# A change to a kernel

A Trainium2 kernel in raw Bass. Each change is traced through the code before it is run; then its result is given, and at the end why.

## The inputs

From the reference program:

~~~python
kernel_name = 'mk_adaln_d1_jaxref_r4_5ee368'
~~~

The reference program's inputs, by name, type and shape:

~~~text
L0_attn_x: float32 [4, 512, 512]
L0_attn_wq: float32 [512, 3072]
L0_attn_wkv_a: float32 [512, 192]
L0_attn_wkv_b: float32 [128, 4096]
L0_attn_wo: float32 [2048, 512]
L0_ffn_wa: float32 [512, 16]
L0_ffn_rg: float32 [16, 512, 256]
L0_ffn_rgb: float32 [16, 256]
L0_ffn_rw1: float32 [16, 512, 256]
L0_ffn_rb1: float32 [16, 256]
L0_ffn_rw2: float32 [16, 256, 512]
L0_ffn_rb2: float32 [16, 512]
L0_ffn_sg: float32 [2, 512, 256]
L0_ffn_sgb: float32 [2, 256]
L0_ffn_sw1: float32 [2, 512, 256]
L0_ffn_sb1: float32 [2, 256]
L0_ffn_sw2: float32 [2, 256, 512]
L0_ffn_sb2: float32 [2, 512]
L0_c: float32 [4, 512]
L0_wmod: float32 [512, 3072]
~~~

## The kernel

This version passes the check below. Parts that the changes do not touch are left out, as marked.

~~~python
from contextlib import ExitStack
import numpy as np
import concourse.bass as bass
from concourse import mybir
ALU = mybir.AluOpType
ACT = mybir.ActivationFunctionType
AX = mybir.AxisListType
F32 = mybir.dt.float32
F32R = mybir.dt.float32r
BF16 = mybir.dt.bfloat16
I32 = mybir.dt.int32
U32 = mybir.dt.uint32
B, S, D = 4, 512, 512
H, NOPE, ROPE, VD, LORA = 16, 128, 64, 128, 128
E, SH, F = 16, 2, 256
P = 128
DC = D // P
# ... lines 18 to 24 left out
HALF = ROPE // 2
# ... lines 26 to 31 left out
    def __init__(self, eng, sem, base=0):
        self.eng, self.sem, self.base, self.n = eng, sem, base, 0
# ... lines 34 to 39 left out
class Kernel:
    def __init__(self, nc, ctx, ins, out):
# ... lines 42 to 51 left out
        self.qpe_d = d("qpe_d", [B, H * HALF // P, P, P // HALF, S], F32)
# ... lines 53 to 60 left out
        self.ident = self.sb("ident", [P, P], F32)
    def sb(self, name, shape, dt, ctx=None):
        return (ctx or self.ctx).enter_context(self.nc.sbuf_tensor(name, shape, dt))
    def ps(self, name, shape, dt, ctx):
        return ctx.enter_context(self.nc.psum_tensor(name, shape, dt))
    def sem(self, name):
        self.sems.append(self.nc.alloc_semaphore(name=name))
        return self.sems[-1]
# ... lines 69 to 73 left out
def split3(nc, out, pairs):
    last = None
    for n, (sh, sl, mh, ml) in enumerate(pairs):
# ... lines 77 to 80 left out
class Front:
    def __init__(self, K, ctx):
# ... lines 83 to 90 left out
        self.csT = sb("f_csT", [P, DC, B], F32)
        self.x_in, self.t_in = [K.sem("p_x_in0"), K.sem("p_x_in1")], K.sem("p_t_in")
        self.pch, self.dch, self.step_v = K.sem("p_pch"), K.sem("p_dch"), K.sem("p_step_v")
        self.var_ok, self.rstd_ok, self.x_n = K.sem("p_var_ok"), K.sem("p_rstd_ok"), K.sem("p_x_n")
# ... lines 95 to 107 left out
    def norm(self, nc, dve, b, x):
        dve.wait_ge(self.rstd_ok, b + 1)
        for t in range(TB):
            m = nc.vector.tensor_scalar(x[:, t], x[:, t], self.mv[:, t, 0:1], self.rs[:, t:t + 1], ALU.subtract, ALU.mult)
        m.then_inc(self.x_n, 1)
# ... lines 113 to 115 left out
class Batch:
# ... lines 117 to 129 left out
        self.K = K
# ... lines 131 to 133 left out
    def load_q(self, sp, g, u):
        sp.dma_start(self.qpe[:, u].bitcast(F32), self.K.qpe_d.rearrange("b g (h r) k n -> (b g h) (r k) n", r=HALF)[bass.ds(g, 1)]
                     .rearrange("a p n -> p (a n)")).then_inc(self.q_in[u], 16)
    def raw(self, sp, b, e, q, shared):
        g_, w_, d_ = ("sg", "sw1", "sw2") if shared else ("rg", "rw1", "rw2")
        one = bass.ds(e, 1)
        row = slice(q * P, (q + 1) * P)
        f_, o = slice(q // 2 * P, (q // 2 + 1) * P), q % 2 * (D // 2)
        ins = self.K.ins
        for n, src in enumerate((ins["L0_ffn_" + g_][one, row, :], ins["L0_ffn_" + w_][one, row, :],
# ... lines 144 to 151 left out
    def latents_stored(self, eng):
        eng.wait_ge(self.out_k, 16 * (P // HALF + 1) * B)
        eng.wait_ge(self.out_c, 16 * B)
class Weights:
    def __init__(self, K, ctx):
        sb = lambda n, s, d: K.sb(n, s, d, ctx)
        self.spare = sb("w_spare", [P, DC, 2, S], F32)
        self.hl = sb("w_hl", [P, 2, 2, D], F32R)
        self.ml = sb("w_ml", [P, 2, 2, D], F32R)
        self.wq = sb("w_wq", [P, 2, DC, P], F32)
        self.wo = sb("w_wo", [P, 2, D], F32)
        self.wkv = sb("w_wkv", [P, 2, KVD], F32)
        self.wqT = sb("w_wqT", [P, D], F32)
        self.kvT = sb("w_kvT", [P, KVD], F32)
        self.wm = sb("w_wm", [P, 2, DC, D], F32)
        self.mrow = sb("w_mrow", [B, 2, D], F32)
        self.msgn = sb("w_msgn", [B, D], F32)
def stage_front(K, N, X, A, W, modcol):
    nc = K.nc
    NQ = H * ROPE
    NC = LORA + ROPE
    GH = P // HALF
    NG = H // GH
    KST = 16 * (GH + 1)
    FEW = B - 1
    assert NG == TB == DC == 4 and ROPE + ROPE == P and 1 + FEW * (NG + 1) == H
    batch = lambda f: (f + 1) % B
    head_l = lambda b: 1 + b * (NG + 1)
    head_g = lambda b, g: head_l(b) + 1 + g
    MODS = {(0, 1): 2, (0, 3): 3}
    CHUNKS = {0: [0], 1: [1], 2: [2, 3], 3: []}
    with ExitStack() as ctx:
        sb = lambda n, s, d: K.sb(n, s, d, ctx)
        wpe = sb("p_wpe", [P, DC, 2, NG, 2, P], F32R)
        wc = sb("p_wc", [P, DC, 2, 2 * P], F32R)
        mc = sb("p_mc", [P, 2, 2, DC], F32)
        hT = [sb("p_hT", [P, DC, 2, S], F32R), A.hT[:, 0]]
        ck_ = sb("p_ck", [P, 2, 2, S], F32R)
        cr_ = sb("p_cr", [P, TB, 2, P], F32R)
        qs = sb("p_qs", [P, 2, 4, S], F32R)
        xs = [X.x0, N.x]
        hf = N.acc[:, 0:2]
        cf = N.acc[:, 2]
        kr = N.acc[:, 3]
        qc = N.t[:, :, :].rearrange("p (a b) n -> p a b n", a=2)
        qr = N.h[:, :, :].rearrange("p (a b) n -> p a b n", a=2)
        tab = N.rows
        cs, csg = N.t[0:B, 0], N.t[0:B, 1]
        maskf = N.acc[:, 3, 0:P]
        ck = lambda b, n: A.cT[:, 0] if b == FEW and n == 0 else ck_[:, n]
        cr = lambda b: cr_ if b < FEW else A.cv
        wcst = N.h[:, :, :].rearrange("p a n -> p (a n)")[:, 0:DC * NC].rearrange("p (c n) -> p c n", c=DC)
        wst = qs[:, :, :, :].bitcast(F32).rearrange("p a b n -> p (a b n)").rearrange("p (c n) -> p c n", c=DC)
        px = K.ps("p_px", [P, 2, S], F32, ctx)
        pc = K.ps("p_pc", [P, 2, S], F32, ctx)
# ... lines 207 to 212 stand in the diff
        cp, c_hi, c_lo = K.sem("p_cp"), K.sem("p_c_hi"), K.sem("p_c_lo")
        k_rd, k_rot, k_hi, k_lo = K.sem("p_k_rd"), K.sem("p_k_rot"), K.sem("p_k_hi"), K.sem("p_k_lo")
        qp, q_rd, rot, q_hi, q_lo = K.sem("p_qp"), K.sem("p_q_rd"), K.sem("p_rot"), K.sem("p_q_hi"), K.sem("p_q_lo")
        ct, r_hi, r_lo = K.sem("p_ct"), K.sem("p_r_hi"), K.sem("p_r_lo")
        out_h, out_q, out_k, out_c = A.out_h, A.out_q, A.out_k, A.out_c
# ... lines 218 to 224 stand in the diff
        in_s, out_s = [K.sem("w_in0"), K.sem("w_in1")], A.out_s
        tr, ev, mm, s_hi, s_lo = K.sem("w_tr"), K.sem("w_ev"), K.sem("w_mm"), K.sem("w_hi"), K.sem("w_lo")
        def store_q(sp, b, g):
            sp.wait_ge(q_lo, b * NG + g + 1)
            sp.dma_start(K.qpe_d[batch(b), g].rearrange("p k n -> p (k n)"),
                         qs[:, g % 2].rearrange("p k n -> p (k n)").bitcast(F32)).then_inc(out_q[g % 2], 16)
        def sync(sp, late):
            def load_x(b):
                sp.dma_start(xs[b % 2][:, :, :], K.ins["L0_attn_x"][batch(b)].rearrange("(t p) n -> p t n", p=P)).then_inc(X.x_in[b % 2], 16)
            def load(h):
                u = h % 2
                sp.dma_start(W.wq[:, u], K.ins["L0_attn_wq"].rearrange("(c p) n -> p c n", p=P)[
                    :, :, h * QD:h * QD + NOPE]).then_inc(in_s[u], 16)
                sp.dma_start(W.wkv[:, u], K.ins["L0_attn_wkv_b"][:, h * KVD:(h + 1) * KVD]).then_inc(in_s[u], 16)
                sp.dma_start(W.wo[:, u], K.ins["L0_attn_wo"][h * VD:(h + 1) * VD, :]).then_inc(in_s[u], 16)
            def load_mod(v):
                sp.dma_start(W.wm[:, v % 2], K.ins["L0_wmod"].rearrange("(c p) (v n) -> v p c n", p=P, n=D)[v]
                             ).then_inc(wm_in[v % 2], 16)
            def head(h):
                u = h % 2
                if h + 2 < H:
                    sp.wait_ge(mm, h + 1)
                    load(h + 2)
                sp.wait_ge(s_lo, 2 * h + 2)
                sp.dma_start(K.wqk_d[h:h + 1].rearrange("a p s c n -> p (a s) (c n)"),
                             W.hl[:, u].bitcast(F32)).then_inc(out_s[u], 16)
                sp.dma_start(K.mhl_d[h // 2, :, u], W.ml[:, u].bitcast(F32)).then_inc(out_s[u], 16)
            def store_h(b):
                sp.wait_ge(h_hi, b * DC + DC)
                sp.wait_ge(h_lo, b * DC + DC)
                sp.dma_start(K.hT_d[batch(b)].rearrange("p c s n -> p (c s n)"),
                             hT[b % 2].rearrange("p c s n -> p (c s n)").bitcast(F32)).then_inc(out_h[b % 2], 16)
            def store_k(b):
                sp.wait_ge(c_lo, b + 1)
                sp.dma_start(K.cT_d[batch(b)].rearrange("p s n -> p (s n)"),
                             ck_[:, 0].rearrange("p s n -> p (s n)").bitcast(F32)).then_inc(out_k, 16)
                sp.wait_ge(k_lo, b + 1)
                for k in range(GH):
                    sp.dma_start(K.kpe_d[batch(b), k::GH].rearrange("p s n -> p (s n)"),
                                 ck_[k * HALF:(k + 1) * HALF, 1].rearrange("p s n -> p (s n)").bitcast(F32)).then_inc(out_k, 16)
            def store_c(b):
                sp.wait_ge(r_lo, b + 2)
                sp.dma_start(K.c_d[batch(b)].rearrange("p t s n -> p (t s n)"),
                             cr_[:, :, :, :].rearrange("p t s n -> p (t s n)").bitcast(F32)).then_inc(out_c, 16)
            def store_mod(v):
                sp.wait_ge(mod_ok, v - 1)
# ... lines 271 to 280 stand in the diff
                sp.dma_start(wst[:, c].rearrange("p (h q) -> p h q", q=ROPE), wqv[:, c, :, NOPE:QD]).then_inc(w_in, 16)
            sp.dma_start(maskf, K.ins["c_const"][1]).then_inc(mask_in, 16)
            load_x(1)
            load(1)
            sp.dma_start(N.rows[:, :, :], K.ins["c_rope"].rearrange("a p n -> p a n")).then_inc(t_in, 16)
            sp.wait_ge(row_mm, 2)
            load_mod(2)
            load_mod(3)
            head(0)
            for b in range(FEW):
                if b + 2 < B:
                    sp.wait_ge(x_t, b * DC + DC)
                    load_x(b + 2)
                store_h(b)
                if b:
                    store_q(sp, b - 1, NG - 1)
                head(head_l(b))
                for g in range(NG):
                    if g:
                        store_q(sp, b, g - 1)
                    if g == 1:
                        store_k(b)
                    elif g == 2:
                        store_c(b)
                    head(head_g(b, g))
                    if (b, g) in MODS:
                        store_mod(MODS[b, g])
            b = FEW
            store_q(sp, b - 1, NG - 1)
            for u in range(2):
                sp.wait_ge(out_s[u], 32 * (H // 2))
                sp.wait_ge(mod_out[u], 16 * (len(MODS) // 2))
            for i in range(2):
                A.load_w(sp, i, i)
                A.raw(sp, i, 0, i, False)
            sp.wait_ge(k_lo, b + 1)
            sp.wait_ge(out_h[0], 16 * (B // 2 + 1))
            A.latents_stored(sp)
            late()
            for k in range(GH):
                sp.dma_start(A.kpe[k::GH, 0].rearrange("p s n -> p (s n)").bitcast(F32),
                             ck_[k * HALF:(k + 1) * HALF, 1].rearrange("p s n -> p (s n)").bitcast(F32)).then_inc(k_in, 16)
            store_q(sp, b, 0)
            sp.wait_ge(out_q[0], 16 * (b * NG // 2 + 2))
            for i in range(2):
                A.load_q(sp, i, i)
            for g in range(1, NG - 1):
                store_q(sp, b, g)
        def last_rows(sp):
            store_q(sp, FEW, NG - 1)
        def gpsimd(pool):
            def add(b, g):
                pool.wait_ge(q_rd, b * NG + g + 3)
                nc.gpsimd.tensor_tensor(qr[:, g % 2, 0], qc[:, 0, 0], qc[:, 1, 1], ALU.subtract)
                nc.gpsimd.tensor_tensor(qr[:, g % 2, 1], qc[:, 0, 1], qc[:, 1, 0], ALU.add).then_inc(rot, 1)
            def q_low(b, g):
                pool.wait_ge(q_hi, b * NG + g + 1)
                nc.gpsimd.tensor_tensor(qs[:, g % 2, 1::2], qr[:, g % 2], qs[:, g % 2, 0::2].bitcast(F32),
                                        ALU.subtract).then_inc(q_lo, 1)
# ... lines 340 to 345 stand in the diff
            X.rstd(nc, pool, 1)
            for b in range(B):
                for g in range(NG):
                    add(b, g)
                    if g == NG - 1 and b + 2 < B:
                        X.rstd(nc, pool, b + 2)
                    q_low(b, g)
            pool.wait_ge(q_lo, B * NG)
        def scalar(act):
            def h_high(b, c):
                v = b % 2
                act.wait_ge(x_t, b * DC + c + 1)
                if c == 0:
                    act.wait_ge(mc_ok, b + 1)
                act.wait_ge(out_h[v], b // 2 * 16 + 16)
                nc.scalar.activation(hT[v][:, c, 0], px[:, c % 2], ACT.Identity, bias=mc[:, v, 0, c:c + 1],
                                     scale=mc[:, v, 1, c:c + 1]).then_inc(h_hi, 1)
            def q_high(b, g):
                act.wait_ge(rot, b * NG + g + 2)
                act.wait_ge(out_q[g % 2], (b * 2 + g // 2) * 16 + 16)
                nc.scalar.activation(qs[:, g % 2, 0::2], qr[:, g % 2], ACT.Copy).then_inc(q_hi, 1)
            def take(h):
                act.wait_ge(tr, h + 1)
                nc.scalar.activation(W.wqT[:, :], pw, ACT.Copy).then_inc(ev, 1)
                nc.scalar.activation(W.kvT[:, :], pm[:, 0:KVD], ACT.Copy).then_inc(ev, 1)
            def high(h):
                u = h % 2
                act.wait_ge(mm, h + 1)
                if h >= 2:
                    act.wait_ge(out_s[u], h // 2 * 32)
                nc.scalar.activation(W.hl[:, u, 0], pw, ACT.Copy).then_inc(s_hi, 1)
                nc.scalar.activation(W.ml[:, u, 0], pm, ACT.Copy).then_inc(s_hi, 1)
            def latents(b):
                act.wait_ge(cp, b * 2 + 1)
                nc.scalar.activation(cf, pc[:, 0], ACT.Copy)
                act.wait_ge(out_k, b * KST + KST)
                nc.scalar.activation(ck(b, 0)[:, 0], pc[:, 0], ACT.Copy).then_inc(c_hi, 1)
            def rope_key(b):
                act.wait_ge(k_rot, b + 1)
                nc.scalar.activation(ck(b, 1)[:, 0], kr, ACT.Copy).then_inc(k_hi, 1)
            def turned(b):
                act.wait_ge(ct, b + 1)
                if b < FEW:
                    act.wait_ge(out_c, b * 16 + 16)
                nc.scalar.activation(cr(b)[:, :, 0], pc[:, 0].rearrange("p (t n) -> p t n", t=TB), ACT.Copy).then_inc(r_hi, 1)
            for u in range(2):
                act.sem_inc(out_h[u], 16)
                act.sem_inc(out_q[u], 16)
            act.sem_inc(out_k, KST)
            act.sem_inc(out_c, 16)
            act.wait_ge(c_in, 16)
            nc.scalar.activation(csg, cs, ACT.Sigmoid).then_inc(silu, 1)
            act.wait_ge(wc_in, 16)
            nc.scalar.activation(wc[:, :, 0, 0:P], wcst[:, :, 0:LORA], ACT.Copy).then_inc(w_hi, 1)
            for e in range(2):
                part = wcst[:, :, LORA + e:NC:2]
                for i in range(2):
                    o = P + (e * 2 + i) * HALF
                    nc.scalar.activation(wc[:, :, 0, o:o + HALF], part, ACT.Copy).then_inc(w_hi, 1)
# ... lines 405 to 411 left out
            for c in range(DC):
                for e in range(2):
                    nc.scalar.activation(wpe[:, c, 0, :, e].rearrange("p g (h r) -> p g h r", r=HALF),
                                         wst[:, c, e::2].rearrange("p (g h r) -> p g h r", h=GH, r=HALF),
                                         ACT.Copy).then_inc(w_hi, 1)
# ... lines 417 to 440 left out
        def vector(dve):
            ch = Chain(dve, dch)
            def columns(b):
                nc.vector.tensor_copy(mc[:, b % 2], modcol[:, batch(b)]).then_inc(mc_ok, 1)
            def stats(b):
                X.stats(nc, dve, b, xs[b % 2], (b % 2, b // 2 * 16 + 16))
            def norm(b):
                X.norm(nc, dve, b, xs[b % 2])
                columns(b)
            def h_whole_low(b, c):
                v = b % 2
                dve.wait_ge(h_hi, b * DC + c + 1)
                nc.vector.tensor_scalar(hf[:, c % 2], px[:, c % 2], mc[:, v, 1, c:c + 1], mc[:, v, 0, c:c + 1],
                                        ALU.mult, ALU.add).then_inc(h_full, 1)
                dve.wait_ge(h_full, b * DC + c + 1)
                nc.vector.tensor_tensor(hT[v][:, c, 1], hf[:, c % 2], hT[v][:, c, 0].bitcast(F32), ALU.subtract).then_inc(h_lo, 1)
            def low(h):
                u = h % 2
                dve.wait_ge(s_hi, 2 * h + 1)
                nc.vector.tensor_tensor(W.hl[:, u, 1], pw, W.hl[:, u, 0].bitcast(F32), ALU.subtract).then_inc(s_lo, 1)
                dve.wait_ge(s_hi, 2 * h + 2)
                nc.vector.tensor_tensor(W.ml[:, u, 1], pm, W.ml[:, u, 0].bitcast(F32), ALU.subtract).then_inc(s_lo, 1)
            def mod_row(v):
                m = W.mrow[:, v % 2]
                dve.wait_ge(mod_mm, v - 1)
                nc.vector.tensor_copy(m, pr).then_inc(mod_ev, 1)
                dve.wait_ge(mod_ev, v - 1)
                if v == 2:
                    ch.after(nc.vector.tensor_scalar(W.msgn[:, :], m, 0.0, 2.0, ALU.is_ge, ALU.mult))
                    ch.after(nc.vector.tensor_scalar(W.msgn[:, :], W.msgn[:, :], -1.0, None, ALU.add))
                    ch.after(nc.vector.tensor_tensor(m, m, W.msgn[:, :], ALU.mult))
                    ch.after(nc.vector.tensor_scalar(m, m, 0.25, None, ALU.max))
                    ch.after(nc.vector.tensor_tensor(m, m, W.msgn[:, :], ALU.mult))
                dve.sem_inc(mod_ok, 1)
            def latents(b):
                dve.wait_ge(c_hi, b + 1)
                nc.vector.tensor_tensor(ck(b, 0)[:, 1], pc[:, 0], ck(b, 0)[:, 0].bitcast(F32), ALU.subtract).then_inc(c_lo, 1)
            def rope_key(b):
                dve.wait_ge(cp, b * 2 + 2)
                dve.wait_ge(rot, b * NG + 1)
                nc.vector.tensor_tensor(qc[:, 0, 0], pc[:, 1], tab[:, 2], ALU.mult)
                nc.vector.tensor_tensor(qc[ROPE:P, 1, 0], pc[0:ROPE, 1], tab[0:ROPE, 3], ALU.mult)
                nc.vector.tensor_tensor(qc[0:ROPE, 1, 0], pc[ROPE:P, 1], tab[ROPE:P, 3], ALU.mult).then_inc(k_rd, 1)
                dve.wait_ge(k_rd, b + 2)
                nc.vector.tensor_tensor(kr, qc[:, 0, 0], qc[:, 1, 0], ALU.add).then_inc(k_rot, 1)
            def rope_key_low(b):
                dve.wait_ge(k_hi, b + 1)
                nc.vector.tensor_tensor(ck(b, 1)[:, 1], kr, ck(b, 1)[:, 0].bitcast(F32), ALU.subtract).then_inc(k_lo, 1)
            def turned(b):
                dve.wait_ge(r_hi, b + 1)
                nc.vector.tensor_tensor(cr(b)[:, :, 1], pc[:, 0].rearrange("p (t n) -> p t n", t=TB),
                                        cr(b)[:, :, 0].bitcast(F32), ALU.subtract).then_inc(r_lo, 1)
            def rotate(b, g):
                dve.wait_ge(qp, b * NG + g + 1)
                dve.wait_ge(rot, b * NG + g + 1)
                src = pq[:, g % 2 if b == FEW else 0]
                for k in range(2):
                    m = nc.vector.tensor_tensor(qc[:, k], src, tab[:, k:k + 1].broadcast_to([P, 2, S]), ALU.mult)
                m.then_inc(q_rd, 1)
            dve.sem_inc(q_rd, 2)
            for credit in (r_lo, k_rd, rot):
                dve.sem_inc(credit, 1)
            dve.wait_ge(silu, 1)
            nc.vector.tensor_tensor(csg, csg, cs, ALU.mult).then_inc(silu, 1)
            dve.wait_ge(cs_t, 1)
# ... lines 506 to 526 stand in the diff
                h_whole_low(0, c)
            low(0)
            for c in range(DC):
                for e in range(2):
                    dve.wait_ge(w_hi, 5 + c * 2 + e + 1)
                    v_ = lambda s: wpe[:, c, s, :, e].rearrange("p g (h r) -> p g h r", r=HALF)
                    nc.vector.tensor_tensor(v_(1), wst[:, c, e::2].rearrange("p (g h r) -> p g h r", h=GH, r=HALF),
                                            v_(0).bitcast(F32), ALU.subtract).then_inc(w_lo, 1)
            stats(1)
            dve.wait_ge(t_in, 16)
            for b in range(B):
                latents(b)
                if b < FEW:
                    norm(b + 1)
                    low(head_l(b))
                rope_key(b)
                for g in range(NG):
                    if g == 0:
                        dve.wait_ge(k_rot, b + 1)
                    rotate(b, g)
                    if g == 0:
                        rope_key_low(b)
                    if b < FEW:
                        low(head_g(b, g))
                        for c in CHUNKS[g]:
                            h_whole_low(b + 1, c)
                    if g == 1:
                        turned(b)
                    if (b, g) in MODS:
                        mod_row(MODS[b, g])
                    if g == NG - 1 and b + 2 < B:
                        stats(b + 2)
            dve.wait_ge(k_in, 16 * GH)
        def tensor(pe):
            def x_trans(b, c):
                if b or c >= 2:
                    pe.wait_ge(h_full, b * DC + c - 1)
                for t in range(TB):
                    m = nc.tensor.transpose(px[:, c % 2, t * P:(t + 1) * P], xs[b % 2][:, t, c * P:(c + 1) * P], K.ident[:, :])
                m.then_inc(x_t, 1)
            def product(out, b, w):
                h = hT[b % 2]
                return split3(nc, out, [(w(c, 0), w(c, 1), h[:, c, 0], h[:, c, 1]) for c in range(DC)])
            def latent(b, n):
                if n == 0:
                    pe.wait_ge(r_lo, b + 1)
                    pe.wait_ge(k_rd, b + 1)
                    pe.wait_ge(w_lo, 5)
                product(pc[:, n], b, lambda c, s: wc[:, c, s, n * P:(n + 1) * P]).then_inc(cp, 1)
            def turned(b):
                pe.wait_ge(c_lo, b + 1)
                for t in range(TB):
                    m = nc.tensor.transpose(pc[:, 0, t * P:(t + 1) * P], cf[:, t * P:(t + 1) * P], K.ident[:, :])
                m.then_inc(ct, 1)
            def transposes(h):
                u = h % 2
                pe.wait_ge(in_s[u], h // 2 * 48 + 48)
                if h:
                    pe.wait_ge(s_lo, 2 * h)
                for c in range(DC):
                    nc.tensor.transpose(pw[:, c * P:(c + 1) * P], W.wq[:, u, c], K.ident[:, :])
                for n in range(2):
                    t = nc.tensor.transpose(pm[:, n * P:(n + 1) * P], W.wkv[:, u, n * P:(n + 1) * P], K.ident[:, :])
                t.then_inc(tr, 1)
            def products(h):
                pe.wait_ge(ev, 2 * h + 2)
                for c in range(DC):
                    nc.tensor.matmul(pw[:, c * P:(c + 1) * P], W.wqT[:, c * P:(c + 1) * P], W.kvT[:, 0:P], start=True, stop=True)
                nc.tensor.matmul(pm, W.kvT[:, P:2 * P], W.wo[:, h % 2], start=True, stop=True).then_inc(mm, 1)
            def mod(b, v):
                pe.wait_ge(k_rd, b + 2)
                if v > 2:
                    pe.wait_ge(mod_ev, v - 2)
                pe.wait_ge(wm_in[v % 2], v // 2 * 16 + 16)
                for c in range(DC):
                    m = nc.tensor.matmul(pr, X.csT[:, c], W.wm[:, v % 2, c], start=c == 0, stop=c == DC - 1)
                m.then_inc(mod_mm, 1)
            def queries(b, g, e):
                s = g % 2 if b == FEW else 0
                return product(pq[:, s, e], b, lambda c, w: wpe[:, c, w, g, e])
            pe.wait_ge(const_in, 16)
            pe.wait_ge(silu, 2)
            for c in range(DC):
# ... lines 610 to 630 stand in the diff
            products(0)
            pe.wait_ge(col_ok, 1)
            for b in range(FEW):
                pe.wait_ge(h_lo, b * DC + DC)
                latent(b, 0)
                transposes(head_l(b))
                if b:
                    pe.wait_ge(mod_ev, min(2 * b, len(MODS)))
                latent(b, 1)
                products(head_l(b))
                for g in range(NG):
                    if b + g == 0:
                        pe.wait_ge(w_lo, 5 + 2 * DC)
                    pe.wait_ge(q_rd, b * NG + g + 2)
                    queries(b, g, 0)
                    transposes(head_g(b, g))
                    queries(b, g, 1).then_inc(qp, 1)
                    products(head_g(b, g))
                    if (b, g) in MODS:
                        mod(b, MODS[b, g])
                    pe.wait_ge(x_n, b + 2)
                    for c in CHUNKS[g]:
                        x_trans(b + 1, c)
                    if g == 1:
                        turned(b)
            b = FEW
            pe.wait_ge(h_lo, b * DC + DC)
            latent(b, 0)
            latent(b, 1)
            pe.wait_ge(s_lo, 2 * H)
            for g in range(NG):
                if g != 1:
                    pe.wait_ge(q_rd, b * NG + g + (2 if g == 0 else 1))
                queries(b, g, 0)
                queries(b, g, 1).then_inc(qp, 1)
                if g == 1:
                    turned(b)
    return (sync, gpsimd, scalar, vector, tensor, last_query, last_rows), (q_rd, 2 + B * NG), mask_z
class SecondNorm:
    def __init__(self, K, ctx):
        self.K = K
        sb = lambda n, s, d: K.sb(n, s, d, ctx)
        self.acc = sb("n_acc", [P, TB, D], F32)
        self.x = sb("n_x", [P, TB, D], F32)
        self.t = sb("n_t", [P, TB, D], F32)
        self.h = sb("n_h", [P, TB, D], F32)
        self.rows = sb("n_rows", [P, 4, D], F32)
        self.b2 = sb("n_b2", [P, D], F32)
        self.st = sb("n_st", [P, TB, 6], F32)
        self.mv = sb("n_mv", [P, TB, 2], F32)
        self.ve = sb("n_ve", [P, TB], F32)
        self.rs = sb("n_rs", [P, TB], F32)
        self.half = sb("n_half", [P, TB], F32)
    def sems(self, pre):
        s = lambda n: self.K.sem(pre + n)
        self.loaded, self.pch, self.dch, self.step = s("n_loaded"), s("n_pch"), s("n_dch"), s("n_step")
        self.acc_used, self.x1_ok, self.var_ok = s("n_acc_used"), s("n_x1_ok"), s("n_var_ok")
        self.h2_out, self.base_out = s("n_h2_out"), s("n_base_out")
        self.rstd_ok = s("n_rstd_ok")
    def prepare(self, pool):
        nc, ins = self.K.nc, self.K.ins["L0_ffn_sb2"]
        self.chain = Chain(pool, self.pch)
        self.cleared()
        self.chain.after(nc.gpsimd.memset(self.half[:, :], -0.5))
        for e in range(SH):
            pool.dma_start(self.t[:, e], ins[e:e + 1, :].broadcast_to([P, D])).then_inc(self.loaded, 16)
        pool.wait_ge(self.loaded, 16 * SH)
        self.chain.after(nc.gpsimd.tensor_tensor(self.b2[:, :], self.t[:, 0], self.t[:, 1], ALU.add))
    def cleared(self):
# ... lines 700 to 702 left out
        K = self.K
# ... lines 704 to 706 left out
    def steps(self, pool, b):
        K, nc, tt = self.K, self.K.nc, self.K.nc.gpsimd.tensor_tensor
# ... lines 709 to 720 left out
        row = lambda v: lambda i: self.rows[:, v:v + 1].broadcast_to([P, 1, D])
        tile_of = lambda src: lambda i: src[:, i:i + 1]
        tiles(t, self.acc, row(0), ALU.mult, ch.sem)
# ... lines 724 to 727 left out
        for i in range(TB):
            nc.gpsimd.tensor_scalar(self.h[:, i], self.x[:, i], self.mv[:, i, 0:1], self.rs[:, i:i + 1],
                                    ALU.subtract, ALU.mult).then_inc(ch.sem, 1)
            ch.n += 1
        pool.wait_ge(ch.sem, ch.base + ch.n)
        tiles(h, h, row(2), ALU.mult, ch.sem)
        tiles(h, h, row(1), ALU.add, ch.sem)
        pool.dma_start(K.h2_d[b * S:(b + 1) * S].rearrange("(t p) n -> p t n", p=P), h[:, :, :]).then_inc(self.h2_out, 16)
        tiles(t, h, lambda i: self.b2[:, :].unsqueeze(1).broadcast_to([P, 1, D]), ALU.add, ch.sem)
        tiles(t, t, row(3), ALU.mult, ch.sem)
# ... lines 738 to 759 left out
    def last_scaled(self, dve, h):
        dve.wait_ge(self.rstd_ok, 1)
        for i in range(TB):
            self.K.nc.vector.tensor_scalar(h[:, i], self.x[:, i], self.mv[:, i, 0:1], self.rs[:, i:i + 1],
                                           ALU.subtract, ALU.mult).then_inc(self.dch, 1)
# ... lines 765 to 788 left out
def stage_attention(K, N, X, A, front, rotated, mask_z):
# ... lines 790 to 796 left out
    with ExitStack() as ctx:
# ... lines 798 to 805 left out
        mrow = sb("a_mrow", [B, 2, D], F32)
        nmax, rsum, rinv = stat[:, 0], stat[:, 1], stat[:, 2]
        mh = sb("a_mh", [P, 2, 2, 2, D], F32R)
        wm = sb("a_wm", [P, 2, DC, D], F32)
        pT = sb("a_pT", [P, 2, 2, NPT], F32R)
        oT = sb("a_oT", [P, 2, 2, S], F32R)
        msgn = wm[0:B, 0, 0]
        acc = N.acc
        mask = X.mask
# ... lines 815 to 881 left out
        with nc.Block() as block:
            @block.sync
            def _(sp):
# ... lines 885 to 935 left out
                def load_wm():
                    for u in range(2):
                        sp.dma_start(wm[:, u], K.ins["L0_wmod"].rearrange("(c p) (v n) -> v p c n", p=P, n=D)[4 + u]
# ... lines 939 to 959 left out
            def _(pool):
# ... lines 961 to 971 left out
                def signs():
                    ch, m = Chain(pool, mod_ch), mrow[:, 1]
# ... lines 974 to 979 left out
                    pool.dma_start(K.mod_d[:, 4 * D:6 * D], mrow[:, :, :].rearrange("b v n -> b (v n)")).then_inc(mod_out, 16)
# ... lines 981 to 1017 left out
            def _(act):
# ... lines 1019 to 1033 left out
                def p_high(g, u):
                    for k, (src, dst, _) in enumerate(groups):
# ... lines 1036 to 1073 left out
            def _(dve):
# ... lines 1075 to 1092 left out
                def mod_row(u):
                    dve.wait_ge(mod_mm, u + 1)
                    if u:
                        nc.vector.tensor_copy(mrow[:, u], spare_bank[u]).then_inc(mod_ev, 1)
                    else:
                        nc.vector.tensor_scalar(mrow[:, u], spare_bank[u], 1.0, None, ALU.add).then_inc(mod_ev, 1)
                def q_low(g):
                    dve.wait_ge(q_hi, g + 1)
                    nc.vector.scalar_tensor_tensor(out=qT[:, 1], in0=psX[:, :], scalar=SCALE, in1=qT[:, 0].bitcast(F32),
                                                   op0=ALU.mult, op1=ALU.subtract).then_inc(q_lo, 1)
                def o_low(n, half, bank=psY[:, :]):
                    cols = HALF_[half][0]
                    dve.wait_ge(o_hi, n * 2 + half + 1)
                    nc.vector.tensor_tensor(oT[:, :, 1, cols], two_of(bank), oT[:, :, 0, cols].bitcast(F32),
                                            ALU.subtract).then_inc(o_lo, 1)
                def p_low(g, u):
                    for k, (src, dst, _) in enumerate(groups):
                        dve.wait_ge(p_hi, g * 3 + k + 1)
                        nc.vector.tensor_tensor(pT[:, u, 1, dst], src, pT[:, u, 0, dst].bitcast(F32), ALU.subtract).then_inc(p_lo, 1)
                def split_low(b, i):
                    dve.wait_ge(sp_hi, i + 1)
                    nc.vector.tensor_tensor(ws[:, b, 1], rw[:, b], ws[:, b, 0].bitcast(F32), ALU.subtract).then_inc(sp_lo, 1)
# ... lines 1115 to 1154 left out
                for i, (n, t) in enumerate(rest):
# ... lines 1156 to 1162 left out
            def _(pe):
# ... lines 1164 to 1184 left out
                def values(n, half, bank=psY[:, :], ahead=0):
# ... lines 1186 to 1192 left out
                    for m, (j, i, k, cs, ps) in enumerate(parts):
# ... lines 1194 to 1197 left out
                def mod(u, cs):
                    pe.wait_ge(wm_in[u], 16)
                    for c in cs:
                        m = nc.tensor.matmul(spare_bank[u], X.csT[:, c], wm[:, u, c], start=c == 0, stop=c == DC - 1)
                    if c == DC - 1:
                        m.then_inc(mod_mm, 1)
                def transposes(g):
                    pe.wait_ge(nr, g * 4 + 4)
                    for k, (dst, _, parts) in enumerate(groups):
                        for j, o in parts:
                            for i in range(j, TB):
                                m = nc.tensor.transpose(dst[:, o + (i - j) * P:o + (i - j + 1) * P],
                                                        pr[i][:, j * P:(j + 1) * P], K.ident[:, :])
# ... lines 1211 to 1250 left out
                for i, (n, t) in enumerate(rest):
# ... lines 1252 to 1255 left out
def stage_ffn(K, N, w1):
# ... lines 1257 to 1267 left out
    with ExitStack() as ctx:
# ... lines 1269 to 1298 left out
        row = sb("s_row", [P, 2], F32)
# ... lines 1300 to 1330 left out
        before = small[:, E:E + E * E].rearrange("p (e f) -> p e f", f=E)
# ... lines 1332 to 1343 left out
        py = pl[:, 0:FC * PB]
        pgf = pg[:, :, :, :].rearrange("p a b n -> p (a b) n")
        final = {LAST: [po[:, 0], po[:, 1], px[:, :], pl[:, :]], 2: [pg[:, 0, 0], pg[:, 0, 1], pg[:, 1, 0], pg[:, 1, 1]]}
        sem = lambda n: K.sem("s_" + n)
# ... lines 1348 to 1387 left out
        with nc.Block() as block:
            @block.sync
            def _(sp):
# ... lines 1391 to 1413 left out
                sp.dma_start(row[:, 0:1], K.ins["c_row"]).then_inc(c_in, 16)
# ... lines 1415 to 1425 left out
                for p in (0, 32):
                    for n, (name, o) in enumerate((("rgb", 0), ("rb1", F))):
# ... lines 1428 to 1487 left out
                for i, t in enumerate(turns):
# ... lines 1489 to 1493 left out
            def _(pool):
# ... lines 1495 to 1525 left out
                for i, t in enumerate(turns):
# ... lines 1527 to 1638 left out
            def _(dve):
# ... lines 1640 to 1643 left out
                def h_low(b, c):
                    dve.wait_ge(h_hi, turn(c, b) + 1)
                    tt_(hT[:, b, c, 1], spot(c, b), hT[:, b, c, 0].bitcast(F32), ALU.subtract).then_inc(h_lo, 1)
# ... lines 1647 to 1652 left out
                def y_low(b, m):
                    dve.wait_ge(y_hi, place_of[b] * NU + m + 1)
                    tt_(yT[:, m, 1], ys[:, m % 2], yT[:, m, 0].bitcast(F32), ALU.subtract).then_inc(y_lo, 1)
# ... lines 1656 to 1664 left out
                def constants_():
                    dve.wait_ge(c_in, 48)
                    ch.after(v.tensor_copy(tri[:, :], trif))
                    ch.after(v.tensor_scalar(ids, blk[:, 0:NT], float(P), row[:, 0:1], ALU.mult, ALU.add))
                def best(m, hot):
                    if hot is oh1:
                        dve.wait_ge(sig, 1)
                    ch.after(v.tensor_reduce(m[:, :], af, AX.X, ALU.max))
                    ch.after(tt_(t1, af, over(m[:, :]), ALU.is_equal))
                    ch.after(tt_(t1, t1, under(rev), ALU.mult))
                    ch.after(v.tensor_reduce(mt[:, :], t1, AX.X, ALU.max))
# ... lines 1676 to 1682 left out
                def ranked():
                    dve.wait_ge(ranks, 2)
                    for k, hot in enumerate((oh1, oh2)):
                        ch.after(tt_(t1, pr.rearrange("p (t e) -> p t e", e=E), hot, ALU.mult))
                        ch.after(v.tensor_reduce(rk[:, k], t1, AX.X, ALU.add))
# ... lines 1688 to 1692 left out
                def counts():
# ... lines 1694 to 1697 left out
                    ch.after(v.tensor_reduce(first[:, :], tt, AX.X, ALU.add))
                def blocks_of():
                    ch.after(tt_(prod, hots, first[:, :].unsqueeze(1).broadcast_to([P, TOP * NT, E]), ALU.mult))
                    ch.after(v.tensor_reduce(own, prod, AX.X, ALU.add))
# ... lines 1702 to 1713 left out
                def tables():
# ... lines 1715 to 1718 left out
                    ch.after(v.tensor_reduce(bef[:, 0], cmp, AX.X, ALU.add))
                    ch.after(v.tensor_reduce(bef[:, 1], cmp[:, :, RS - 1::RS], AX.X, ALU.add))
# ... lines 1721 to 1724 left out
                    ch.after(v.tensor_scalar(row[:, 1:2], row[:, 0:1], -32.0, None, ALU.add))
                    ch.after(v.memset(sel[64:P], 0.0))
                    ch.after(v.tensor_scalar(sel[0:32], bef[0:32, 0], row[0:32, 0:1], None, ALU.is_equal))
                    ch.after(v.tensor_scalar(sel[32:64], bef[32:64, 0], row[32:64, 1:2], None, ALU.is_equal))
# ... lines 1729 to 1737 left out
                tt_(two[:, :], K.ident[0:2 * E, 0:E], K.ident[0:2 * E, E:2 * E], ALU.add)
# ... lines 1739 to 1741 left out
                tt_(wa[:, :, E:2 * E], waf[:, :, :], wa[:, :, 0:E].bitcast(F32), ALU.subtract).then_inc(wa_ok, 1)
# ... lines 1743 to 1795 left out
                def x_low(k, u):
                    dve.wait_ge(x_hi, k + 1)
                    tt_(xT[:, u % 2, 1], px[:, :].rearrange("p (c n) -> p c n", c=DC), xT[:, u % 2, 0].bitcast(F32),
                        ALU.subtract).then_inc(x_lo, 1)
# ... lines 1800 to 1804 left out
                for t in range(TB - 1):
                    if t == 1:
                        dve.wait_ge(bs_hi, 1)
                        tt_(bs[32:32 + E].rearrange("p a n -> p (a n)"), braw[32:32 + E].rearrange("p a n -> p (a n)"),
                            eT[32:32 + E].rearrange("p u s f n -> p (u s f n)").bitcast(F32), ALU.subtract).then_inc(bs_ok, 1)
# ... lines 1810 to 1812 left out
                def step(j, u):
# ... lines 1814 to 1823 left out
                    tt_(eT[:, u % 2, 1], py.rearrange("p (f n) -> p f n", f=FC), eT[:, u % 2, 0].bitcast(F32),
                        ALU.subtract).then_inc(e_lo, 1)
# ... lines 1826 to 1837 left out
                def combine(its):
# ... lines 1839 to 1844 left out
                    for k, i in enumerate(its):
                        dve.wait_ge(cch, n + k + 1)
                        tt_(at[:, i % NA], at[:, i % NA], gb4[:, turns[i] // TB], ALU.mult).then_inc(cch, 1)
                    for k, i in enumerate(its):
# ... lines 1849 to 1900 left out
            def _(pe):
                def x_trans(b, c):
                    n = turn(c, b)
                    if n >= 6:
                        pe.wait_ge(h_lo, n if b == LAST and c else n - 1)
                    src = N.h if b in (0, LAST) else hx[:, b % 2]
                    for t in range(TB):
                        m = nc.tensor.transpose(spot(c, b)[:, t * P:(t + 1) * P], src[:, t, c * P:(c + 1) * P], K.ident[:, :])
                    m.then_inc(x_t, 1)
# ... lines 1910 to 1947 left out
                def part(b, t, ms, dst=None):
# ... lines 1949 to 1955 left out
                def first_two(b, between=None):
                    pe.wait_ge(y_lo, b * NU + NU - 1)
                    for t in range(2):
# ... lines 1959 to 1964 left out
                        part(b, t, range(NU - 1))
# ... lines 1966 to 1968 left out
                    for t in range(2):
                        part(b, t, [NU - 1]).then_inc(sh_o, 1)
                def closing(b):
# ... lines 1972 to 1975 left out
                    for t in range(2):
# ... lines 1977 to 1980 left out
                        part(b, t, range(NU - 1), final[b][t])
                    pe.wait_ge(y_lo, n + NU)
                    for t in range(2):
                        part(b, t, [NU - 1], final[b][t]).then_inc(sh_o, 1)
                    if b == 2:
                        pe.wait_ge(y_ok, n + NU)
                    for t in range(2, TB):
                        part(b, t, range(NU), final[b][t]).then_inc(sh_o, 1)
# ... lines 1989 to 2001 left out
                for c in range(DC):
                    x_trans(0, c)
                for m in range(2):
                    first_(0, m, 0, gate)
                    if m == 0:
                        pe.wait_ge(wa_in, 48)
                        for f in range(FC):
                            t = nc.tensor.transpose(po[:, 0, f * 2 * SH:(f + 1) * 2 * SH], bst[:, f * P:(f + 1) * P],
                                                    K.ident[0:2 * SH, 0:2 * SH])
                        t.then_inc(bias_t, 1)
                    pe.wait_ge(hx_in[1 - m], 16)
                    x_trans(1 + m, 0)
                    x_trans(1 + m, 1)
                    first_(0, m, 1, up)
                    x_trans(1 + m, 2)
                    x_trans(1 + m, 3)
# ... lines 2018 to 2023 left out
                x_trans(LAST, 0)
                by_token(0)
                router(1)
                x_trans(LAST, 1)
# ... lines 2028 to 2030 left out
                x_trans(LAST, 2)
                first_(0, 3, 1, up)
                x_trans(LAST, 3)
# ... lines 2034 to 2061 left out
                def trans(k, j, u):
# ... lines 2063 to 2065 left out
                    for c in range(DC):
                        m = nc.tensor.transpose(px[:, c * P:(c + 1) * P], xg[:, u % XS, c * P:(c + 1) * P], K.ident[:, :])
# ... lines 2068 to 2097 left out
                def step(k, e, s, old):
# ... lines 2099 to 2108 left out
                    else:
                        part(1, 3, (3,)).then_inc(sh_o, 1)
                    pe.wait_ge(em, k + 1)
                    for f in range(FC):
                        m = nc.tensor.transpose(py[:, f * PB:(f + 1) * PB], y2[:, u % 2, f * P:(f + 1) * P], K.ident[:, :])
# ... lines 2114 to 2118 left out
                part(1, 3, (0,))
                pe.wait_ge(tab_ok, 1)
                trans(0, 0, 0)
                part(1, 3, (1, 2))
# ... lines 2123 to 2142 left out
def program(nc, ins, out):
    with ExitStack() as ctx:
        K = Kernel(nc, ctx, ins, out)
        K_N = ExitStack()
        with K_N:
            N = SecondNorm(K, K_N)
            with ExitStack() as own:
                W = Weights(K, own)
            hT = K.sb("a_hT", [P, 2, DC, 2, S], F32R, K_N)
            K.rows_in, K.shared_in = nc.alloc_semaphore(name="x_rows_in"), nc.alloc_semaphore(name="x_shared_in")
            modcol = N.b2[:, 0:B * 2 * DC].rearrange("p (b v c) -> p b v c", b=B, v=2)
            with ExitStack() as att:
                A = Batch(K, att, hT)
                X = Front(K, att)
                stage_attention(K, N, X, A, *stage_front(K, N, X, A, W, modcol))
# ... lines 2158 to 2162 left out
def constants():
    inv = (np.float32(1.0) / np.float32(10000.0) ** (np.arange(HALF, dtype=np.float32) * np.float32(2.0)
                                                     / np.float32(ROPE))).astype(np.float32)
    ang = (np.arange(S, dtype=np.float32)[:, None] * inv[None, :]).astype(np.float32)
    cos, sin = np.tile(np.cos(ang).T, (P // HALF, 1)), np.tile(np.sin(ang).T, (P // HALF, 1))
# ... lines 2168 to 2173 left out
    row = np.arange(P, dtype=np.float32)[:, None]
    return {"c_rope": rope, "c_const": const, "c_small": small, "c_row": row}
# ... lines 2176 to 2188 left out
~~~

## The check

Each version is built for the chip and then run in the instruction-level simulator with its race detector on. The run must end, and the outputs must be finite and agree with the reference within bounds. A version can fail by a data race, a semaphore race, a deadlock, NaN or inf, wrong values, a read of memory that it has not written, or a refusal by the build. The simulator fills memory that was never written with NaN and refuses most reads of bytes that still belong to an earlier tile.

## Change 1, to the kernel above

~~~diff
--- before.py
+++ after.py
@@ -207,6 +207,7 @@
         pq = K.ps("p_pq", [P, 2, 2, S], F32, ctx)
         pw, pm = pq[:, 1, 0], pq[:, 1, 1]
         pr = pc[0:B, 1]
+        pcol = lambda v: pc[:, v, 0:DC * B]
         w_in, wc_in, t_in, w_hi, w_lo = (K.sem("p_w_in"), K.sem("p_wc_in"), X.t_in, K.sem("p_w_hi"), K.sem("p_w_lo"))
         x_n, x_t, mc_ok = X.x_n, K.sem("p_x_t"), K.sem("p_mc_ok")
         h_hi, h_full, h_lo = K.sem("p_h_hi"), K.sem("p_h_full"), K.sem("p_h_lo")
@@ -218,7 +219,7 @@
         const_in, c_in, silu, cs_t, cs_ok = (K.sem("w_const_in"), K.sem("w_c_in"), K.sem("w_silu"), K.sem("w_cs_t"),
                                              K.sem("w_cs_ok"))
         wm_in = [K.sem("w_wm_in0"), K.sem("w_wm_in1")]
-        row_mm, row_ok, col_t, col_ok = K.sem("w_row_mm"), K.sem("w_row_ok"), K.sem("w_col_t"), K.sem("w_col_ok")
+        row_mm, col_ok = K.sem("w_row_mm"), K.sem("w_col_ok")
         mask_in, mask_z, k_in = K.sem("w_mask_in"), K.sem("w_mask_z"), K.sem("p_k_in")
         mod_mm, mod_ev, mod_ok, dch = K.sem("w_mod_mm"), K.sem("w_mod_ev"), K.sem("w_mod_ok"), K.sem("w_dch")
         mod_out = [K.sem("w_mod_out0"), K.sem("w_mod_out1")]
@@ -271,10 +272,10 @@
                 sp.dma_start(K.mod_d[:, v * D:(v + 1) * D], W.mrow[:, v % 2]).then_inc(mod_out[v % 2], 16)
             sp.dma_start(K.ident[:, :], K.ins["c_const"][0]).then_inc(const_in, 16)
             sp.dma_start(cs, K.ins["L0_c"]).then_inc(c_in, 16)
+            load_mod(0)
             load_x(0)
-            load_mod(0)
+            load_mod(1)
             sp.dma_start(wcst[:, :, :], K.ins["L0_attn_wkv_a"].rearrange("(c p) n -> p c n", p=P)).then_inc(wc_in, 16)
-            load_mod(1)
             load(0)
             wqv = K.ins["L0_attn_wq"].rearrange("(c p) (h q) -> p c h q", p=P, q=QD)
             for c in range(DC):
@@ -340,6 +341,14 @@
             nc.gpsimd.memset(X.half[:, :], -0.5).then_inc(X.pch, 1)
             pool.wait_ge(X.pch, 1)
             X.rstd(nc, pool, 0)
+            pool.wait_ge(w_hi, 5)
+            nc.gpsimd.tensor_tensor(wc[:, :, 1, 0:P], wcst[:, :, 0:LORA], wc[:, :, 0, 0:P].bitcast(F32), ALU.subtract).then_inc(w_lo, 1)
+            for e in range(2):
+                part = wcst[:, :, LORA + e:NC:2]
+                for i in range(2):
+                    o = P + (e * 2 + i) * HALF
+                    nc.gpsimd.tensor_tensor(wc[:, :, 1, o:o + HALF], part, wc[:, :, 0, o:o + HALF].bitcast(F32),
+                                            ALU.subtract).then_inc(w_lo, 1)
             nc.gpsimd.memset(X.mask[:, 0:S - P], 0.0).then_inc(mask_z, 1)
             pool.wait_ge(mask_in, 16)
             nc.gpsimd.tensor_copy(X.mask[:, S - P:S], maskf).then_inc(mask_z, 1)
@@ -506,21 +515,10 @@
             nc.vector.tensor_copy(X.csT[:, :, :], pw[:, 0:DC * B].rearrange("p (c b) -> p c b", b=B)).then_inc(cs_ok, 1)
             stats(0)
             X.norm(nc, dve, 0, xs[0])
-            dve.wait_ge(row_mm, 1)
-            nc.vector.tensor_copy(W.mrow[:, 0], pw[0:B]).then_inc(row_ok, 1)
-            dve.wait_ge(w_hi, 5)
-            nc.vector.tensor_tensor(wc[:, :, 1, 0:P], wcst[:, :, 0:LORA], wc[:, :, 0, 0:P].bitcast(F32), ALU.subtract).then_inc(w_lo, 1)
-            for e in range(2):
-                part = wcst[:, :, LORA + e:NC:2]
-                for i in range(2):
-                    o = P + (e * 2 + i) * HALF
-                    nc.vector.tensor_tensor(wc[:, :, 1, o:o + HALF], part, wc[:, :, 0, o:o + HALF].bitcast(F32),
-                                            ALU.subtract).then_inc(w_lo, 1)
             dve.wait_ge(row_mm, 2)
-            nc.vector.tensor_scalar(W.mrow[:, 1], pm[0:B], 1.0, None, ALU.add).then_inc(row_ok, 1)
-            dve.wait_ge(col_t, 1)
-            nc.vector.tensor_copy(modcol[:, :, :, :], pc[:, 0, 0:2 * DC * B].rearrange(
-                "p (v c b) -> p b v c", v=2, c=DC)).then_inc(col_ok, 1)
+            nc.vector.tensor_copy(modcol[:, :, 0, :], pcol(0).rearrange("p (c b) -> p b c", b=B))
+            nc.vector.tensor_scalar(modcol[:, :, 1, :], pcol(1).rearrange("p (c b) -> p b c", b=B),
+                                    1.0, None, ALU.add).then_inc(col_ok, 1)
             dve.wait_ge(col_ok, 1)
             columns(0)
             for c in range(DC):
@@ -610,21 +608,16 @@
                 t = nc.tensor.transpose(pw[:, c * B:(c + 1) * B], csg[:, c * P:(c + 1) * P], K.ident[0:B, 0:B])
             t.then_inc(cs_t, 1)
             pe.wait_ge(cs_ok, 1)
-            for v, row in enumerate((pw, pm)):
+            for v in range(2):
                 pe.wait_ge(wm_in[v], 16)
-                for c in range(DC):
-                    m = nc.tensor.matmul(row[0:B], X.csT[:, c], W.wm[:, v, c], start=c == 0, stop=c == DC - 1)
-                m.then_inc(row_mm, 1)
-                if v == 0:
-                    pe.wait_ge(x_n, 1)
-                    x_trans(0, 0)
-                    x_trans(0, 1)
-            pe.wait_ge(row_ok, 2)
-            for v in range(2):
-                for c in range(DC):
-                    o = (v * DC + c) * B
-                    t = nc.tensor.transpose(pc[:, 0, o:o + B], W.mrow[:, v, c * P:(c + 1) * P], K.ident[0:B, 0:B])
-            t.then_inc(col_t, 1)
+                for m in range(DC):
+                    for c in range(DC):
+                        r = nc.tensor.matmul(pcol(v)[:, m * B:(m + 1) * B], W.wm[:, v, c, m * P:(m + 1) * P], X.csT[:, c],
+                                             start=c == 0, stop=c == DC - 1)
+                r.then_inc(row_mm, 1)
+            pe.wait_ge(x_n, 1)
+            x_trans(0, 0)
+            x_trans(0, 1)
             transposes(0)
             x_trans(0, 2)
             x_trans(0, 3)
~~~

### Trace

1. Hunks in order.
 (a) `pcol = lambda v: pc[:, v, 0:DC * B]`: columns 0:16 of each of the two `pc` banks.
 (b) Semaphores `row_ok` and `col_t` are dropped; `row_mm` and `col_ok` stay.
 (c) SP order becomes `load_mod(0)`, `load_x(0)`, `load_mod(1)`, then the `wcst` load.
 (d) Pool gains `wait_ge(w_hi, 5)` and five subtractions into `wc[:, :, 1, ...]`, each incrementing `w_lo`.
 (e) DVE loses those five, the two `W.mrow` writes and the `col_t` wait; it writes `modcol` straight from `pcol(0)` and `pcol(1)`.
 (f) PE computes the columns with `W.wm` stationary and `X.csT` moving; the `mrow` transposes go; `x_trans(0, 0)` and `x_trans(0, 1)` follow both products.

2. Hunk (f), shapes. For v=0, m=0, c=0 the stationary operand `W.wm[:, 0, 0, 0:128]` is [128, 128] and the moving operand `X.csT[:, 0]` is [128, 4], so the output is [128, 4] in `pc[:, 0, 0:4]`. For v=1, m=3, c=3 it is `pc[:, 1, 12:16]`, from columns 384:512. Output row p, column b is the sum over k of wm[k, 128m+p]·csT[k, b], which is what the row product followed by a transpose gave. Both operands are F32.

3. Does a later `start` destroy an earlier group in the same bank? Group m=1 clears the written bits of the whole bank when c=0. The Trainium skill's PSUM page says that only bits are cleared, not data. Group m=0 has already run c=0..3, because m is the outer loop, so nothing more is added to it. Each c=1..3 adds onto columns whose bit its own c=0 set. The sums are right.

4. Who else uses the `pc` banks at that time? DVE reads after `dve.wait_ge(row_mm, 2)`; `r.then_inc` sits on the last matmul of each v, and PE matmuls finish in order. The next PE write to `pc` is `latent(0, 0)`, behind `pe.wait_ge(col_ok, 1)`. `col_ok` is incremented by the second DVE instruction, on a strict FIFO queue, so both reads precede it. The banks do not collide.

5. Layout of `modcol`: `pcol(0).rearrange("p (c b) -> p b c", b=B)` reads column c·4+b for element [b, c], and PE wrote m·4+b. `modcol[:, :, 0, :]` is [128, 4, 4], matching. The 1.0 goes to v=1 only, as in the removed `tensor_scalar(W.mrow[:, 1], pm[0:B], 1.0, ...)`. `columns(0)` waits `col_ok` 1. Each instruction has one PSUM input, which is legal on DVE.

6. Removed wait `row_ok`, 2: it kept `transposes(0)` from overwriting `pw` and `pm` before the rows were read. Now `pw` holds only the `csT` transposes, which DVE copies before `cs_ok`; PE passes `pe.wait_ge(cs_ok, 1)` before the products. `pm` holds nothing yet in the printed lines. `transposes(0)` is therefore safe.

7. `W.wm` reuse: SP waits `row_mm` 2 before `load_mod(2)` and `load_mod(3)`. Two increments occur, one per v, so both slots have been consumed. In hunk (c) each load has its own destination and semaphore and no wait changes. `W.mrow` now has its first writer in `mod_row`, before its store. These close.

8. Could the start deadlock? PE needs `cs_ok` and `wm_in[0]`, `wm_in[1]` at 16; then `x_n` 1, which DVE's norm gives after Pool's `X.rstd(nc, pool, 0)`. Pool's new wait for `w_hi` 5 comes after that rstd. ACT reaches `w_hi` 5 after `c_in`, `silu` and `wc_in`, none of which comes from Pool. DVE's `row_mm` 2 wait stands after `X.norm`, and PE raises it before waiting `x_n`. No cycle is visible.

9. Hunk (d), operands: all in SBUF, tensor_tensor on Pool, output F32R with the hi part bitcast to F32, the same kind as `q_low`. `w_hi` 5 is reached by exactly the five ACT copies of `wc` (one plus four). The reads of `wcst` (in `N.h`) are followed on Pool by its own `qr` writes in `add`, which wait for `q_rd`. The operands are legal.

10. Who consumes `w_lo`? `latent(b, 0)` has `pe.wait_ge(w_lo, 5)`; the first `queries` is behind `pe.wait_ge(w_lo, 5 + 2 * DC)`, which is 13. Who increments it? Pool five times for `wc`, and DVE eight times for `wpe`: `nc.vector.tensor_tensor(v_(1), wst[...], ...).then_inc(w_lo, 1)`. Before the change all 13 increments came from DVE in queue order, so value 5 meant that the `wc` low parts were done. Now they come from two engines.

11. Is some edge forcing Pool's five before DVE's first? DVE's last dependence on Pool before its `w_lo` loop is `rstd_ok` 1 in `X.norm`, and Pool does that rstd before its five. After it DVE waits for `row_mm`, `col_ok`, `h_hi`, `h_full`, `s_hi` and `w_hi` 5+1..5+8, which PE, ACT and DVE itself raise. ACT's `h_high` waits `x_t`, `mc_ok` and `out_h`. PE waits for nothing of Pool's `w_lo` before `latent`. The later `stats(1)` comes after the loop. The left-out ACT lines 405 to 411 and 417 to 440 show nothing here, but ACT would need a wait on `w_lo` or `mask_z` to restore the order, and no printed line suggests one.

12. Follow it by hand. Suppose Pool is held at its second subtraction, `w_lo`=1. DVE runs its loop: c=0, e=0,1 gives 3; c=1, e=0,1 gives 5. `pe.wait_ge(w_lo, 5)` passes in `latent(0, 0)`, and PE reads `wc[:, c, 1, 0:128]`, which Pool did write, and then `wc[:, c, 1, 128:256]` for n=1, of which Pool has not written every part. So the wait at 5 can be met by different sets of increments, and the `wc` read has no proven order after its writes. The wait at 13 is exact, but `product` for the latents runs before it.

13. Is it benign in timing? Pool's five usually finish early, since DVE must go through `row_mm`, four `h_whole_low` and `low(0)` first; values would probably come out right. The detector judges order, though, and the ambiguity of the wait at 5 does not depend on which engine happens to be ahead.

14. Weighing: the column arithmetic, PSUM reuse, `row_mm` and `col_ok` hold. The one fault is `w_lo`, incremented by Pool and DVE with no order between them while PE waits for an intermediate count. The forecast is a semaphore race at `pe.wait_ge(w_lo, 5)`, with the data race on `wc` behind it as the same fault in its second form.

Verdict before the run: it fails with a semaphore race (chance of passing: 9 in 100).

### Result

The version failed with a semaphore race.

~~~text
SemaphoreRace: DVE (I-2744) increments semaphore 128:p_w_lo from 5 to 6 and is not ordered after PE (I-5375)'s wait for it >= 5, which can be met by Pool (I-1021) (incremented it to 1), Pool (I-1022) (incremented it to 2), Pool (I-1023) (incremented it to 3), Pool (I-1024) (incremented it to 4), Pool (I-1025) (incremented it to 5) and also by Pool (I-1021) (incremented it to 1), Pool (I-1022) (incremented it to 2), Pool (I-1023) (incremented it to 3), Pool (I-1024) (incremented it to 4) and this update: on hardware the wait may pass after either.
~~~

## Trying a fix

Steps 10 to 12 found this fault: DVE I-2744, whose `w_lo` update reads 5 to 6, can replace Pool I-1025 as fifth increment for PE I-5375. A `w_lo` 5 wait before DVE's loop orders its eight increments after Pool's five and keeps the total of 13.

~~~diff
--- before.py
+++ after.py
@@ -525,4 +525,5 @@
                 h_whole_low(0, c)
             low(0)
+            dve.wait_ge(w_lo, 5)
             for c in range(DC):
                 for e in range(2):
~~~

DVE's eight increments now follow the five that PE's wait counts, so that wait can be met only by Pool, and 13 stays exact. Pool's five need only `rstd` 0 and `w_hi` 5, neither of which needs the later DVE loop, so no cycle appears. The remaining risk is a second fault hidden by the first, in the new column products or the `modcol` writes; steps 2 to 7 found none, so passing is likely. Chance of passing: 88 in 100.

The patched version passed the check.

The run confirms that `dve.wait_ge(w_lo, 5)` removes the reported race without a deadlock and with right values; the patched version was not run on a chip. It cures the fault and keeps the whole change. It gives up an overlap: DVE's `wpe` subtractions, which use nothing that Pool writes, can no longer run beside Pool's five. A separate semaphore for Pool's increments, with both PE waits adapted, would leave them independent.

## Why change 1 failed

The message names an update that is not ordered after the wait and that can stand in for an increment the wait counted. The rule behind it is that an increment which a `>=` wait does not count, and which can stand in for one that the wait counted, must be ordered after the wait, or after the increments that the wait counted. The new DVE wait supplies the second of these orders.

In the passing kernel DVE made all 13 increments, with the `wc` five first in its own queue, so 5 meant those five.

The chip could be harmed too: the message says the wait may pass after either on hardware, and by the code `latent(0, 1)` could then use missing low parts in columns 224:256 of `wc[:, :, 1]` (not run).

The trace in hindsight. The forecast was right, and steps 10 to 12 decided it. Step 12 takes one Pool increment and four of DVE's, where the message names the neighbouring mix of four and one; both follow from the same missing order. Step 13's "usually finish early" is a guess about timing, though the run did have Pool's five first. Step 11 leaned on left-out ACT lines holding no order; the result settles that doubt. The data race on `wc` in step 14 was not reported separately. The patched version closes it as well, since only Pool's five can now bring `w_lo` to 5.

To carry over. When some increments of a semaphore move to another engine, check every wait below the semaphore's total: if an increment that the wait does not count can stand in for one that it counts, and is ordered neither after the wait nor after the increments that it counts, that count no longer tells whose work is done.
